# A change to a kernel

A Trainium2 kernel in raw Bass. Each change is traced through the code before it is run; then its result is given, and at the end why.

## The inputs

From the reference program:

~~~python
kernel_name = 'mk_dlrm_tower_d1_rec_r8_f8b1e9'
~~~

The reference program's inputs, by name, type and shape:

~~~text
dense_ctx: float32 [512, 16]
ids: int32 [512, 50]
tbl_0: float32 [1250, 16]
tbl_1: float32 [1000, 16]
tbl_2: float32 [125000, 16]
tbl_3: float32 [125000, 16]
tbl_4: float32 [1250, 16]
tbl_5: float32 [1000, 16]
tbl_6: float32 [1250, 16]
tbl_7: float32 [1000, 16]
tbl_8: float32 [125000, 16]
tbl_9: float32 [1000, 16]
tbl_10: float32 [12500, 16]
tbl_11: float32 [1250, 16]
tbl_12: float32 [125000, 16]
tbl_13: float32 [125000, 16]
tbl_14: float32 [12500, 16]
tbl_15: float32 [1000, 16]
tbl_16: float32 [125000, 16]
tbl_17: float32 [1000, 16]
tbl_18: float32 [12500, 16]
tbl_19: float32 [125000, 16]
tbl_20: float32 [1000, 16]
tbl_21: float32 [1250, 16]
tbl_22: float32 [125000, 16]
tbl_23: float32 [1250, 16]
tbl_24: float32 [1250, 16]
tbl_25: float32 [125000, 16]
tbl_26: float32 [1000, 16]
tbl_27: float32 [12500, 16]
tbl_28: float32 [1250, 16]
tbl_29: float32 [12500, 16]
tbl_30: float32 [125000, 16]
tbl_31: float32 [1000, 16]
tbl_32: float32 [12500, 16]
tbl_33: float32 [12500, 16]
tbl_34: float32 [12500, 16]
tbl_35: float32 [1000, 16]
tbl_36: float32 [125000, 16]
tbl_37: float32 [125000, 16]
tbl_38: float32 [125000, 16]
tbl_39: float32 [12500, 16]
tbl_40: float32 [1250, 16]
tbl_41: float32 [12500, 16]
tbl_42: float32 [1250, 16]
tbl_43: float32 [1250, 16]
tbl_44: float32 [12500, 16]
tbl_45: float32 [1250, 16]
tbl_46: float32 [1250, 16]
tbl_47: float32 [1250, 16]
tbl_48: float32 [1000, 16]
tbl_49: float32 [1000, 16]
W_top1: float32 [1241, 512]
b_top1: float32 [512]
W_top2: float32 [512, 256]
b_top2: float32 [256]
W_top3: float32 [256, 1]
~~~

## The kernel

This version passes the check below.

~~~python
import concourse.bass as bass
from concourse import mybir
from contextlib import ExitStack
BATCH = 512
FIELDS = 50
DIM = 16
P = 128
TILES = BATCH // P
HIDDEN1, HIDDEN2 = 512, 256
ROWS = [1250, 1000, 125000, 125000, 1250, 1000, 1250, 1000, 125000, 1000, 12500, 1250, 125000, 125000, 12500,
        1000, 125000, 1000, 12500, 125000, 1000, 1250, 125000, 1250, 1250, 125000, 1000, 12500, 1250, 12500,
        125000, 1000, 12500, 12500, 12500, 1000, 125000, 125000, 125000, 12500, 1250, 12500, 1250, 1250, 12500,
        1250, 1250, 1250, 1000, 1000]
HI = 125
SMALL = [f for f in range(FIELDS) if ROWS[f] == 1250] + [f for f in range(FIELDS) if ROWS[f] == 1000]
BIG = [f for f in range(FIELDS) if ROWS[f] > 1250]
ORDER = SMALL + BIG
NS, NB = len(SMALL), len(BIG)
GROUPS = [(0, 6), (6, 14), (14, 20), (20, 26)]
GROUP = 8
PIECES = [(0, 3), (3, 6)] + GROUPS[1:]
LO = [ROWS[f] // HI for f in SMALL]
LO_AT = [sum(LO[:s]) for s in range(NS + 1)]
HALF = BATCH // 2
STEPS = 2 * len(GROUPS)
SPREADS = [(3, 0, 0, GROUPS[3][0]), (4, 0, *GROUPS[3]), (8, 1, 0, NS)]
LOOKS = [0]
for _n in range(STEPS):
    LOOKS.append(LOOKS[-1] + LO[GROUPS[_n % len(GROUPS)][0]])
BLOCKS = 7
MID_B, HIGH_B, LOW_B = 0, 1, 2
K3 = 3 * DIM
KG = 6 * DIM
SLOTS = 11
MOVES = [(0, 11, 0, 11, 0, 11), (11, 22, 0, 11, 0, 22), (33, 33, 0, 11, 0, 33), (66, 44, 0, 6, 0, 44),
         (110, 10, 0, 10, 0, 1),
         (66, 10, 6, 5, 11, 17), (76, 5, 6, 5, 11, 12),
         (81, 10, 6, 5, 33, 39), (91, 5, 6, 5, 33, 34),
         (96, 14, 6, 5, 22, 28), (120, 5, 0, 5, 22, 23),
         (120, 5, 5, 5, 44, 45)]
DENSE_AT, DENSE_SLOT = 110, 10
SLOT_ROWS = [125] * 10 + [126]
SPF = 512 // FIELDS
FILLS = -(-P // SPF)
GRAM_BANKS = 5
DVE_FILLS = list(range(1, FILLS, 2))
ACT_FILLS = [k for k in range(FILLS) if k not in DVE_FILLS]
GROUPS_CUT = 2
PARTS_CUT = LO_AT[GROUPS[GROUPS_CUT][0]]
OH_RING = 3
ID_RING = 2
TURN = 8
ROUNDS = NB // TURN
def dlrm_tower(nc, a, out):
    f32, bf16, fp16, i32 = mybir.dt.float32, mybir.dt.bfloat16, mybir.dt.float16, mybir.dt.int32
    ALU = mybir.AluOpType
    ACT = mybir.ActivationFunctionType
    ctx = ExitStack()
    with ctx:
        def sb(name, shape, dt):
            return ctx.enter_context(nc.sbuf_tensor(name, shape, dt))
        def pb(name, shape, dt):
            return ctx.enter_context(nc.psum_tensor(name, shape, dt))
        def sem(name):
            return ctx.enter_context(nc.semaphore(name))
        id_scratch = nc.dram_tensor("id_scratch", (NS, BATCH), fp16, kind="Internal").ap()
        ids = sb("ids", [P, TILES, FIELDS], i32)
        ids_h = sb("ids_h", [P, TILES, NS], fp16)
        id_dense_mem = sb("id_dense_mem", [32 + DIM, BATCH], f32)
        id_rows = id_dense_mem[0:NS, 0:BATCH // 2].bitcast(fp16)
        dense_t = id_dense_mem[32:32 + DIM, :]
        id_all = sb("id_all", [HI, ID_RING, GROUP, HALF], fp16)
        iota_i = sb("iota_i", [HI, 18], i32)
        iota_f = sb("iota_f", [HI, 18], f32)
        ident = sb("ident", [P, P], f32)
        ident_b = sb("ident_b", [P, P], bf16)
        ident_h = sb("ident_h", [P, P], fp16)
        gram_mem = sb("gram_mem", [P, FIELDS * P], f32)
        gram = gram_mem[0:FIELDS, :].rearrange("i (j b) -> i j b", b=P)
        tbl = gram_mem[0:HI, 0:LO_AT[NS] * DIM].rearrange("p (l d) -> p l d", d=DIM)
        keep = (LO_AT[NS] - PARTS_CUT) * K3 // 2
        w1_mem = sb("w1_mem", [P, keep + SLOTS * HIDDEN1], f32)
        w1 = w1_mem[:, keep:].rearrange("p (s n) -> p s n", n=HIDDEN1)
        tbl3 = w1_mem[0:HI, 0:LO_AT[NS] * K3 // 2].bitcast(bf16).rearrange("p (l k) -> p l k", k=K3)
        W1_AFTER_ONE = LO_AT[GROUPS[1][0]] * K3 // 2 // HIDDEN1
        W1_OVER = -(-(PARTS_CUT * K3 // 2) // HIDDEN1)
        onehot = sb("onehot", [HI, OH_RING, GROUP, HALF], bf16)
        emb = sb("emb", [P, 2, NB, DIM], f32)
        emb3 = sb("emb3", [P, NB, BLOCKS, DIM], bf16)
        lhs = sb("lhs", [BLOCKS * DIM, TILES, FIELDS, P], bf16)
        rhs = sb("rhs", [KG, TILES, FIELDS, P], bf16)
        z = sb("z", [P, 2, SLOTS, P], f32)
        dense = sb("dense", [P, TILES, DIM], f32)
        warm = sb("warm", [1, 2], f32)
        w2 = sb("w2", [P, HIDDEN1 // P, HIDDEN2], f32)
        vec = sb("vec", [8, P], f32)
        vec_t = sb("vec_t", [P, 8], f32)
        h1 = sb("h1", [P, HIDDEN1 // P, P], f32)
        h2 = sb("h2", [P, HIDDEN2 // P, P], f32)
        y = sb("y", [P, TILES], f32)
        banks = [pb(f"banks{i}", [P, 2, 512], f32) for i in range(2)]
        bank = [banks[i // 2][:, i % 2, :] for i in range(4)]
        ps_tr = [pb(f"ps_tr{i}", [P, TURN, P], bf16) for i in range(2)]
        ps_h1_even = pb("ps_h1_even", [P, HIDDEN1 // P, P], f32)
        ps_h1 = [ps_h1_even[:, :, :], bank[3].rearrange("p (c b) -> p c b", b=P)]
        ps_h2 = pb("ps_h2", [P, 512], f32)
        def h1_at(t, c):
            return ps_h1[t % 2][:, c, :] if t < TILES - 1 else bank[c][:, 0:P]
        gram_banks = [*bank[0:2], *(x[:, :, :].rearrange("p k b -> p (k b)").bitcast(f32) for x in ps_tr)]
        gram_bank = [gram_banks + [ps_h2[:, :] if t < 2 else bank[2]] for t in range(TILES)]
        ps_ids = ps_tr[0][0:NS, 0:TILES, :].bitcast(fp16)
        ps_dense = ps_h1_even[0:DIM, :, :]
        ps_vec = ps_h2[:, 0:8]
        ids_in = sem("ids_in")
        tbl_in = [sem(f"tbl_in{c}") for c in range(len(PIECES))]
        warm_ok = sem("warm_ok")
        w1_in, w2_in, vec_in, dense_in = sem("w1_in"), sem("w2_in"), sem("vec_in"), sem("dense_in")
        ident_zero, ident_ok, ident_b_ok = sem("ident_zero"), sem("ident_ok"), sem("ident_b_ok")
        ident_h_ok = sem("ident_h_ok")
        iota_ok, iota_f_ok = sem("iota_ok"), sem("iota_f_ok")
        ids_h_ok, ids_turned, id_rows_ok = sem("ids_h_ok"), sem("ids_turned"), sem("id_rows_ok")
        id_scratch_ok = sem("id_scratch_ok")
        id_all_in = [sem(f"id_all_in{i}") for i in range(ID_RING)]
        high_ok, rest_ok, mid_ok, tbl3_ok = sem("high_ok"), sem("rest_ok"), sem("mid_ok"), sem("tbl3_ok")
        onehot_ok, onehot_used = sem("onehot_ok"), sem("onehot_used")
        look_copied = sem("look_copied")
        rows_in = [[sem(f"rows_in{t}_{r}") for r in range(ROUNDS)] for t in range(TILES)]
        e_high, e_rest, e_mid, emb3_ok = sem("e_high"), sem("e_rest"), sem("e_mid"), sem("emb3_ok")
        turned, left_ok, right_ok = sem("turned"), sem("left_ok"), sem("right_ok")
        left_in = [sem(f"left_in{i}") for i in range(len(SPREADS))]
        right_in = [sem(f"right_in{i}") for i in range(len(SPREADS))]
        right_big_in = [sem(f"right_big_in{t}") for t in range(TILES - 1)]
        gram_ok = sem("gram_ok")
        gram_out_act, gram_out_dve = sem("gram_out_act"), sem("gram_out_dve")
        z_in = [sem(f"z_in{t}") for t in range(TILES)]
        z_in_pool = sem("z_in_pool")
        dense_z = [sem(f"dense_z{t}") for t in range(TILES)]
        dense_turned, dense_t_ok, vec_turned, vec_t_ok = (sem("dense_turned"), sem("dense_t_ok"),
                                                          sem("vec_turned"), sem("vec_t_ok"))
        layer1, h1_ok, layer2, h2_ok = sem("layer1"), sem("h1_ok"), sem("layer2"), sem("h2_ok")
        layer3, y_ok, out_ok = sem("layer3"), sem("y_ok"), sem("out_ok")
        POOL_MOVES = 4
        Z_COUNT = 16 * len(MOVES)
        def looked(n):
            return banks[n % 2][:, :, :].rearrange("p k (s b) -> p (k s) b", b=HALF)
        def splits(t, r):
            return t + 1 if t < TILES - 1 else TILES + r
        def samples(k):
            return slice(SPF * k, min(SPF * (k + 1), P))
        def filled(t, k):
            n = min(SPF, P - SPF * k)
            return gram_bank[t][k % GRAM_BANKS][0:FIELDS, 0:n * FIELDS].rearrange("i (b j) -> i j b", b=n)
        def move(eng, done, t, row, rows, slot, slots, i, j):
            eng.dma_start(z[row:row + rows, t % 2, slot:slot + slots, :],
                          gram[i:i + rows, j:j + slots, :]).then_inc(done, 16)
        left_copies = [(3 * DIM, HIGH_B * DIM, DIM), (4 * DIM, HIGH_B * DIM, DIM), (5 * DIM, MID_B * DIM, DIM)]
        right_copies = [(0, DIM, 5 * DIM), (5 * DIM, MID_B * DIM, DIM)]
        def load_tables(eng, g, first_table=0, last_table=GROUP):
            for s in range(*PIECES[g])[first_table:last_table]:
                eng.dma_start(tbl[:, LO_AT[s]:LO_AT[s + 1], :],
                              a[f"tbl_{SMALL[s]}"].rearrange("(p l) d -> p l d", l=LO[s])).then_inc(tbl_in[g], 16)
        def table_rows(g):
            return slice(LO_AT[PIECES[g][0]], LO_AT[PIECES[g][1]])
        def parts_at(s):
            return (LO_AT[s] - PARTS_CUT) % LO_AT[NS]
        def parts_rows(g):
            at = parts_at(PIECES[g][0])
            return slice(at, at + LO_AT[PIECES[g][1]] - LO_AT[PIECES[g][0]])
        block = ctx.enter_context(nc.Block())
        @block.sync
        def _(sp):
            sp.dma_start(ids[:, :, :], a["ids"].rearrange("(p t) f -> p t f", t=TILES)).then_inc(ids_in, 16)
            load_tables(sp, 0)
            load_tables(sp, 2, 0, 4)
            sp.wait_ge(id_scratch_ok, 16)
            def spread_ids(n):
                if n >= ID_RING:
                    sp.wait_ge(onehot_ok, LOOKS[n - ID_RING + 1])
                half, (s0, s1) = n // len(GROUPS), GROUPS[n % len(GROUPS)]
                src = id_scratch[s0:s1, HALF * half:HALF * (half + 1)].rearrange("(o f) b -> o f b", o=1)
                sp.dma_start(id_all[:, n % ID_RING, 0:s1 - s0, :],
                             src.broadcast_to((HI, s1 - s0, HALF))).then_inc(id_all_in[n % ID_RING], 16)
            spread_ids(0)
            load_tables(sp, 2, 4)
            spread_ids(1)
            load_tables(sp, 3)
            load_tables(sp, 4)
            sp.dma_start(vec[0:4, :], a["b_top1"].rearrange("(c p) -> c p", p=P)).then_inc(vec_in, 16)
            sp.dma_start(vec[4:6, :], a["b_top2"].rearrange("(c p) -> c p", p=P)).then_inc(vec_in, 16)
            sp.dma_start(vec[6:8, :], a["W_top3"].rearrange("(c p) n -> c (p n)", p=P)).then_inc(vec_in, 16)
            sp.dma_start(dense[:, :, :], a["dense_ctx"].rearrange("(p t) d -> p t d", t=TILES)).then_inc(dense_in, 16)
            sp.dma_start(w1[:, W1_OVER:, :], a["w1_slots"][:, W1_OVER:, :]).then_inc(w1_in, 16)
            spread_ids(2)
            sp.dma_start(w2[:, :, :], a["W_top2"].rearrange("(c p) n -> p c n", p=P)).then_inc(w2_in, 16)
            def dense_to_z(t):
                sp.dma_start(z[DENSE_AT:DENSE_AT + DIM, t % 2, DENSE_SLOT, :],
                             dense_t[:, t * P:(t + 1) * P]).then_inc(dense_z[t], 16)
            def spread_left(i):
                steps, half, s0, s1 = SPREADS[i]
                sp.wait_ge(look_copied, 2 * steps)
                tiles = slice(2 * half, 2 * half + 2)
                for row, src, rows in left_copies:
                    sp.dma_start(lhs[row:row + rows, tiles, s0:s1, :],
                                 lhs[src:src + rows, tiles, s0:s1, :]).then_inc(left_in[i], 16)
            def spread_right(i):
                steps, half, s0, s1 = SPREADS[i]
                tiles = slice(2 * half, 2 * half + 2)
                sp.wait_ge(left_in[i], 16 * len(left_copies))
                for row, src, rows in right_copies:
                    sp.dma_start(rhs[row:row + rows, tiles, s0:s1, :],
                                 lhs[src:src + rows, tiles, s0:s1, :]).then_inc(right_in[i], 16)
            def shift_big(t):
                sp.wait_ge(left_ok, ROUNDS * (t + 1))
                sp.dma_start(rhs[:, t, NS:, :], lhs[DIM:, t, NS:, :]).then_inc(right_big_in[t], 16)
            def fill_z(t, first_move=0, last_move=len(MOVES)):
                sp.wait_ge(gram_out_act, len(ACT_FILLS) * (t + 1))
                sp.wait_ge(gram_out_dve, len(DVE_FILLS) * (t + 1))
                for m in MOVES[first_move:last_move]:
                    move(sp, z_in[t], t, *m)
            spread_ids(3)
            spread_left(0)
            spread_ids(4)
            spread_right(0)
            spread_ids(5)
            spread_left(1)
            shift_big(0)
            spread_right(1)
            spread_ids(6)
            sp.wait_ge(dense_t_ok, 1)
            dense_to_z(0)
            dense_to_z(1)
            sp.wait_ge(onehot_used, LOOKS[len(GROUPS) + 1])
            sp.dma_start(w1[:, 0:W1_AFTER_ONE, :], a["w1_slots"][:, 0:W1_AFTER_ONE, :]).then_inc(w1_in, 16)
            fill_z(0, 0, 5)
            spread_ids(7)
            fill_z(0, 5, 8)
            sp.wait_ge(onehot_used, LOOKS[len(GROUPS) + GROUPS_CUT])
            sp.dma_start(w1[:, W1_AFTER_ONE:W1_OVER, :],
                         a["w1_slots"][:, W1_AFTER_ONE:W1_OVER, :]).then_inc(w1_in, 16)
            fill_z(0, 8)
            shift_big(1)
            spread_left(2)
            fill_z(1, 0, 4)
            spread_right(2)
            fill_z(1, 4)
            for t in range(2, TILES):
                if t < TILES - 1:
                    shift_big(t)
                sp.wait_ge(layer1, 4 * (t - 1))
                dense_to_z(t)
                fill_z(t, 0 if t < TILES - 1 else POOL_MOVES)
            sp.wait_ge(y_ok, TILES)
            sp.dma_start(out.rearrange("(p t) o -> p (t o)", t=TILES), y[:, :]).then_inc(out_ok, 16)
            sp.wait_ge(out_ok, 16)
        @block.gpsimd
        def _(pool):
            pool.memset(ident[:, :], 0.0).then_inc(ident_zero, 1)
            pool.iota(iota_i[:, 0:10], pattern=[[1, 10]], base=0, channel_multiplier=10)
            pool.iota(iota_i[:, 10:18], pattern=[[1, 8]], base=0, channel_multiplier=8).then_inc(iota_ok, 1)
            pool.wait_ge(ident_zero, 1)
            pool.affine_select(out=ident[:, :], in_=ident[:, :], compare_op=ALU.not_equal, fill=1.0, base=0,
                               pattern=[[-1, P]], channel_multiplier=1).then_inc(ident_ok, 1)
            pool.wait_ge(ids_in, 16)
            for t in range(TILES):
                if t >= 2:
                    pool.wait_ge(emb3_ok, t - 1)
                for k, f in enumerate(BIG):
                    pool.indirect_dma_start(
                        out=emb[:, t % 2, k, :], out_offset=None, in_=a[f"tbl_{f}"],
                        in_offset=bass.IndirectOffsetOnAxis(ap=ids[:, t, NS + k:NS + k + 1], axis=0),
                    ).then_inc(rows_in[t][k // TURN], 16)
            pool.wait_ge(layer1, 4 * (TILES - 2))
            pool.wait_ge(gram_out_act, len(ACT_FILLS) * TILES)
            pool.wait_ge(gram_out_dve, len(DVE_FILLS) * TILES)
            for m in MOVES[:POOL_MOVES]:
                move(pool, z_in_pool, TILES - 1, *m)
        @block.scalar
        def _(act):
            act.wait_ge(warm_ok, 1)
            act.activation(warm[:, 1:2], warm[:, 0:1], ACT.Copy)
            load_tables(act, 1)
            act.wait_ge(id_rows_ok, 1)
            act.dma_start(id_scratch, id_rows).then_inc(id_scratch_ok, 16)
            def high_part(g):
                act.wait_ge(tbl_in[g], 16 * (PIECES[g][1] - PIECES[g][0]))
                act.activation(tbl3[:, parts_rows(g), HIGH_B * DIM:(HIGH_B + 1) * DIM], tbl[:, table_rows(g), :],
                               ACT.Copy).then_inc(high_ok, 1)
            def middle_part(g):
                act.wait_ge(rest_ok, g + 1)
                act.activation(tbl3[:, parts_rows(g), MID_B * DIM:(MID_B + 1) * DIM], tbl[:, table_rows(g), :],
                               ACT.Copy).then_inc(mid_ok, 1)
            def copy_looked(n):
                act.wait_ge(onehot_used, LOOKS[n + 1])
                half, (s0, s1) = n // len(GROUPS), GROUPS[n % len(GROUPS)]
                for side in range(2):
                    tables = (s1 - s0 - side + 1) // 2
                    act.activation(lhs[0:K3, 2 * half:2 * half + 2, s0 + side:s1:2, :].rearrange("k t s p -> k s t p"),
                                   looked(n)[64 * side:64 * side + K3, 0:tables, :]
                                   .rearrange("k s (t p) -> k s t p", p=P), ACT.Copy).then_inc(look_copied, 1)
            def copy_turned(t, r):
                act.wait_ge(turned, ROUNDS * t + r + 1)
                rows, bank_at = (BLOCKS * DIM, r % 2) if t < TILES - 1 else (KG, 0)
                act.activation(lhs[0:rows, t, NS + TURN * r:NS + TURN * (r + 1), :],
                               ps_tr[bank_at][0:rows, :, :], ACT.Copy).then_inc(left_ok, 1)
            def gram_out(t):
                if t >= 1:
                    act.wait_ge(z_in[t - 1], Z_COUNT)
                for k in ACT_FILLS:
                    act.wait_ge(gram_ok, FILLS * t + k + 1)
                    act.activation(gram[:, :, samples(k)], filled(t, k), ACT.Copy).then_inc(gram_out_act, 1)
            high_part(0)
            high_part(1)
            middle_part(0)
            middle_part(1)
            high_part(2)
            for n in range(len(GROUPS)):
                if n >= 1:
                    copy_looked(n - 1)
                if n + 2 < len(PIECES):
                    middle_part(n + 2)
                if n + 3 < len(PIECES):
                    high_part(n + 3)
            copy_turned(0, 0)
            copy_looked(3)
            copy_turned(0, 1)
            copy_turned(0, 2)
            copy_looked(4)
            gram_out(0)
            copy_looked(5)
            copy_turned(1, 0)
            copy_turned(1, 1)
            copy_looked(6)
            copy_turned(1, 2)
            gram_out(1)
            copy_looked(7)
            for t in (2, 3):
                for r in range(ROUNDS):
                    copy_turned(t, r)
                gram_out(t)
        @block.vector
        def _(dve):
            dve.memset(warm[:, 0:1], 0.0).then_inc(warm_ok, 1)
            dve.wait_ge(ident_ok, 1)
            dve.tensor_copy(ident_h[:, :], ident[:, :]).then_inc(ident_h_ok, 1)
            dve.wait_ge(ids_in, 16)
            dve.tensor_copy(ids_h[:, :, :], ids[:, :, 0:NS]).then_inc(ids_h_ok, 1)
            dve.tensor_copy(ident_b[:, :], ident[:, :]).then_inc(ident_b_ok, 1)
            dve.wait_ge(iota_ok, 1)
            dve.tensor_copy(iota_f[:, :], iota_i[:, :]).then_inc(iota_f_ok, 1)
            dve.wait_ge(ids_turned, 1)
            dve.tensor_copy(id_rows.rearrange("f (t p) -> f t p", p=P), ps_ids).then_inc(id_rows_ok, 1)
            def copy_dense_vec():
                dve.wait_ge(dense_turned, 1)
                dve.tensor_copy(dense_t.rearrange("d (t p) -> d t p", p=P), ps_dense).then_inc(dense_t_ok, 1)
                dve.wait_ge(vec_turned, 1)
                dve.tensor_copy(vec_t[:, :], ps_vec).then_inc(vec_t_ok, 1)
            def rest(g):
                dve.wait_ge(high_ok, g + 1)
                dve.tensor_tensor(tbl[:, table_rows(g), :], tbl[:, table_rows(g), :],
                                  tbl3[:, parts_rows(g), HIGH_B * DIM:(HIGH_B + 1) * DIM],
                                  ALU.subtract).then_inc(rest_ok, 1)
            def low_part(g):
                dve.wait_ge(mid_ok, g + 1)
                dve.tensor_tensor(tbl3[:, parts_rows(g), LOW_B * DIM:(LOW_B + 1) * DIM], tbl[:, table_rows(g), :],
                                  tbl3[:, parts_rows(g), MID_B * DIM:(MID_B + 1) * DIM],
                                  ALU.subtract).then_inc(tbl3_ok, 1)
            def fields_of(t, r):
                k = slice(0, NB) if t < TILES - 1 else slice(TURN * r, TURN * (r + 1))
                e = emb[:, t % 2, k, :]
                n = NB if t < TILES - 1 else TURN
                return e, e.rearrange("p f (o d) -> p f o d", o=1).broadcast_to((P, n, 2, DIM)), emb3[:, k, :, :]
            def split_high(t, r=ROUNDS - 1):
                e, twice, e3 = fields_of(t, r)
                for q in (range(ROUNDS) if t < TILES - 1 else [r]):
                    dve.wait_ge(rows_in[t][q], 16 * TURN)
                if t >= 1:
                    dve.wait_ge(turned, ROUNDS * (t - 1) + r + 1)
                dve.tensor_copy(e3[:, :, 3:5, :], twice).then_inc(e_high, 1)
                dve.wait_ge(e_high, splits(t, r))
                dve.tensor_copy(e3[:, :, HIGH_B, :], e3[:, :, 3, :])
                dve.tensor_tensor(e, e, e3[:, :, 3, :], ALU.subtract).then_inc(e_rest, 1)
            def split_rest(t, r=ROUNDS - 1):
                e, twice, e3 = fields_of(t, r)
                dve.wait_ge(e_rest, splits(t, r))
                dve.tensor_copy(e3[:, :, 5:7, :], twice).then_inc(e_mid, 1)
                dve.wait_ge(e_mid, splits(t, r))
                dve.tensor_copy(e3[:, :, MID_B, :], e3[:, :, 5, :])
                dve.tensor_tensor(e3[:, :, LOW_B, :], e, e3[:, :, 5, :], ALU.subtract).then_inc(emb3_ok, 1)
            def copy_right(r):
                dve.wait_ge(turned, ROUNDS * (TILES - 1) + r + 1)
                dve.tensor_copy(rhs[:, TILES - 1, NS + TURN * r:NS + TURN * (r + 1), :],
                                ps_tr[1][0:KG, :, :]).then_inc(right_ok, 1)
            def compare(n, first_lo=0, last_lo=None):
                half, g = n // len(GROUPS), n % len(GROUPS)
                s0, s1 = GROUPS[g]
                dve.wait_ge(id_all_in[n % ID_RING], 16 * (n // ID_RING + 1))
                base = 0 if LO[s0] == 10 else 10
                for lo in range(LO[s0])[first_lo:last_lo]:
                    c = LOOKS[n] + lo
                    if c >= OH_RING:
                        dve.wait_ge(onehot_used, c - OH_RING + 1)
                    dve.tensor_scalar(onehot[:, c % OH_RING, 0:s1 - s0, :], id_all[:, n % ID_RING, 0:s1 - s0, :],
                                      iota_f[:, base + lo:base + lo + 1], None, ALU.is_equal).then_inc(onehot_ok, 1)
                    if lo == 4 and n + 2 < len(PIECES):
                        rest(n + 2)
                if n + 2 < len(PIECES):
                    low_part(n + 2)
            def gram_out(t):
                if t >= 1:
                    dve.wait_ge(z_in[t - 1], Z_COUNT)
                for k in DVE_FILLS:
                    dve.wait_ge(gram_ok, FILLS * t + k + 1)
                    dve.tensor_copy(gram[:, :, samples(k)], filled(t, k)).then_inc(gram_out_dve, 1)
            def relu1(t):
                if t >= 1:
                    dve.wait_ge(layer2, t)
                for c in range(HIDDEN1 // P):
                    dve.wait_ge(layer1, 4 * t + (c + 1 if t == TILES - 1 else 4))
                    dve.tensor_scalar(h1[:, c, :], h1_at(t, c), vec_t[:, c:c + 1], 0.0, ALU.add, ALU.max
                                      ).then_inc(h1_ok, 1)
            def relu2(t):
                dve.wait_ge(layer2, t + 1)
                if t >= 1:
                    dve.wait_ge(layer3, t)
                for c in range(HIDDEN2 // P):
                    dve.tensor_scalar(h2[:, c, :], ps_h2[:, c * P:(c + 1) * P], vec_t[:, 4 + c:5 + c], 0.0,
                                      ALU.add, ALU.max).then_inc(h2_ok, 1)
            def copy_y(t):
                dve.wait_ge(layer3, t + 1)
                dve.tensor_copy(y[:, t:t + 1], ps_h2[:, 2 * P:2 * P + 1]).then_inc(y_ok, 1)
            dve.wait_ge(iota_f_ok, 1)
            rest(0)
            rest(1)
            low_part(0)
            low_part(1)
            compare(0)
            compare(1)
            compare(2)
            copy_dense_vec()
            compare(3, 0, 2)
            split_high(0)
            compare(3, 2, 4)
            split_rest(0)
            compare(3, 4)
            compare(4)
            compare(5, 0, 8)
            gram_out(0)
            compare(5, 8)
            compare(6, 0, 1)
            split_high(1)
            compare(6, 1, 3)
            split_rest(1)
            compare(6, 3)
            compare(7, 0, 7)
            gram_out(1)
            compare(7, 7)
            split_high(2)
            split_rest(2)
            relu1(0)
            relu2(0)
            split_high(3, 0)
            split_rest(3, 0)
            copy_y(0)
            gram_out(2)
            copy_right(0)
            split_high(3, 1)
            split_rest(3, 1)
            copy_right(1)
            split_high(3, 2)
            split_rest(3, 2)
            copy_right(2)
            relu1(1)
            gram_out(3)
            relu2(1)
            copy_y(1)
            relu1(2)
            relu2(2)
            copy_y(2)
            relu1(3)
            relu2(3)
            copy_y(3)
        @block.tensor
        def _(pe):
            pe.wait_ge(ident_h_ok, 1)
            pe.wait_ge(ids_h_ok, 1)
            for t in range(TILES):
                last = pe.transpose(ps_ids[:, t, :], ids_h[:, t, :], ident_h[:, :])
            last.then_inc(ids_turned, 1)
            pe.wait_ge(ident_b_ok, 1)
            pe.wait_ge(id_rows_ok, 1)
            def turn_dense_vec():
                pe.wait_ge(dense_in, 16)
                for t in range(TILES):
                    last = pe.transpose(ps_dense[:, t, :], dense[:, t, :], ident[:, :])
                last.then_inc(dense_turned, 1)
                pe.wait_ge(vec_in, 48)
                pe.transpose(ps_vec, vec[:, :], ident[0:8, 0:8]).then_inc(vec_turned, 1)
            def turn(t, r):
                pe.wait_ge(emb3_ok, splits(t, r))
                n = ROUNDS * t + r
                e3 = emb3[:, :, :, :].rearrange("p f k d -> p f (k d)")
                if t < TILES - 1:
                    if n >= 1:
                        pe.wait_ge(left_ok, n - 1 if r > 0 else n)
                    for k in range(TURN):
                        last = pe.transpose(ps_tr[r % 2][0:BLOCKS * DIM, k, :], e3[:, TURN * r + k, :], ident_b[:, :])
                else:
                    pe.wait_ge(left_ok, n)
                    if r > 0:
                        pe.wait_ge(right_ok, r)
                    for side in range(2):
                        for k in range(TURN):
                            last = pe.transpose(ps_tr[side][0:KG, k, :],
                                                e3[:, TURN * r + k, DIM * side:DIM * side + KG], ident_b[:, :])
                last.then_inc(turned, 1)
            def look(n, first_lo=0, last_lo=None):
                s0, s1 = GROUPS[n % len(GROUPS)]
                pe.wait_ge(tbl3_ok, n % len(GROUPS) + 2)
                if n >= 2:
                    pe.wait_ge(look_copied, 2 * (n - 1))
                for lo in range(LO[s0])[first_lo:last_lo]:
                    c = LOOKS[n] + lo
                    pe.wait_ge(onehot_ok, c + 1)
                    for s in range(s0, s1):
                        e, side = (s - s0) // 2, (s - s0) % 2
                        last = pe.matmul(looked(n)[64 * side:64 * side + K3, e, :],
                                         lhsT=tbl3[:, parts_at(s) + lo, :], rhs=onehot[:, c % OH_RING, s - s0, :],
                                         start=lo == 0 and e % 2 == 0,
                                         stop=lo == LO[s0] - 1 and (e % 2 == 1 or s >= s1 - 2))
                    last.then_inc(onehot_used, 1)
            def gram_banks_free(tiles):
                pe.wait_ge(gram_out_dve, len(DVE_FILLS) * tiles)
                pe.wait_ge(gram_out_act, len(ACT_FILLS) * tiles)
            def operands_in(t):
                pe.wait_ge(z_in[t], Z_COUNT if t < TILES - 1 else Z_COUNT - 16 * POOL_MOVES)
                if t == TILES - 1:
                    pe.wait_ge(z_in_pool, 16 * POOL_MOVES)
                    gram_banks_free(TILES)
                pe.wait_ge(dense_z[t], 16)
                pe.wait_ge(w1_in, 48)
                if t >= 2:
                    pe.wait_ge(h1_ok, 4 * (t - 1))
            def product(t, c, s):
                r = SLOT_ROWS[s]
                done = pe.matmul(h1_at(t, c), lhsT=w1[0:r, s, c * P:(c + 1) * P], rhs=z[0:r, t % 2, s, :],
                                 start=s == 0, stop=s == SLOTS - 1)
                if s == SLOTS - 1:
                    done.then_inc(layer1, 1)
            def first(t, chunks):
                if 0 in chunks:
                    operands_in(t)
                for c in chunks:
                    for s in range(SLOTS):
                        product(t, c, s)
            def gram_tile(t, looked):
                for i, (_, half, _, _) in enumerate(SPREADS):
                    if half == t // 2:
                        pe.wait_ge(left_in[i], 16 * len(left_copies))
                        pe.wait_ge(right_in[i], 16 * len(right_copies))
                pe.wait_ge(left_ok, ROUNDS * (t + 1))
                if t < TILES - 1:
                    pe.wait_ge(right_big_in[t], 16)
                else:
                    pe.wait_ge(right_ok, ROUNDS)
                pe.wait_ge(look_copied, 2 * looked)
                gram_banks_free(t)
                for k in range(FILLS):
                    k0 = k - GRAM_BANKS
                    if k0 in DVE_FILLS:
                        pe.wait_ge(gram_out_dve, len(DVE_FILLS) * t + DVE_FILLS.index(k0) + 1)
                    elif k0 in ACT_FILLS:
                        pe.wait_ge(gram_out_act, len(ACT_FILLS) * t + ACT_FILLS.index(k0) + 1)
                    for n, b in enumerate(range(SPF * k, min(SPF * (k + 1), P))):
                        last = pe.matmul(gram_bank[t][k % GRAM_BANKS][0:FIELDS, n * FIELDS:(n + 1) * FIELDS],
                                         lhsT=lhs[0:KG, t, :, b], rhs=rhs[:, t, :, b], start=True, stop=True)
                    last.then_inc(gram_ok, 1)
            def second(t):
                pe.wait_ge(h1_ok, 4 * (t + 1))
                pe.wait_ge(w2_in, 16)
                if t == 0:
                    pe.wait_ge(vec_t_ok, 1)
                else:
                    pe.wait_ge(y_ok, t)
                for c in range(HIDDEN2 // P):
                    for k in range(HIDDEN1 // P):
                        last = pe.matmul(ps_h2[:, c * P:(c + 1) * P], lhsT=w2[:, k, c * P:(c + 1) * P],
                                         rhs=h1[:, k, :], start=k == 0, stop=k == HIDDEN1 // P - 1)
                last.then_inc(layer2, 1)
            def third(t):
                pe.wait_ge(h2_ok, 2 * (t + 1))
                for c in range(HIDDEN2 // P):
                    last = pe.matmul(ps_h2[:, 2 * P:2 * P + 1], lhsT=h2[:, c, :], rhs=vec_t[:, 6 + c:7 + c],
                                     start=c == 0, stop=c == HIDDEN2 // P - 1)
                last.then_inc(layer3, 1)
            look(0)
            look(1)
            turn_dense_vec()
            look(2)
            look(3, 0, 6)
            turn(0, 0)
            look(3, 6)
            turn(0, 1)
            look(4, 0, 4)
            turn(0, 2)
            look(4, 4)
            look(5, 0, 5)
            gram_tile(0, 5)
            look(5, 5)
            gram_banks_free(1)
            look(6, 0, 3)
            turn(1, 0)
            turn(1, 1)
            look(6, 3)
            turn(1, 2)
            look(7, 0, 4)
            first(0, [0])
            gram_tile(1, 7)
            look(7, 4)
            gram_banks_free(2)
            first(0, [1])
            turn(2, 0)
            first(0, [2])
            turn(2, 1)
            first(0, [3])
            turn(2, 2)
            second(0)
            first(1, [0])
            third(0)
            gram_tile(2, STEPS)
            gram_banks_free(3)
            turn(3, 0)
            first(1, [1])
            turn(3, 1)
            first(1, [2, 3])
            turn(3, 2)
            first(2, [0])
            gram_tile(3, STEPS)
            second(1)
            first(2, [1])
            third(1)
            first(2, [2, 3])
            first(3, [0])
            second(2)
            first(3, [1])
            third(2)
            first(3, [2, 3])
            second(3)
            third(3)
def slot_rows():
    def pair(i, j):
        x, y = sorted((ORDER[i], ORDER[j]))
        return x * FIELDS - x * (x + 1) // 2 + y - x - 1
    where, placed = [], set()
    for row, rows, slot, slots, i, j in MOVES:
        for r in range(rows):
            for c in range(slots):
                if i + r < j + c and (i + r, j + c) not in placed:
                    placed.add((i + r, j + c))
                    where.append((slot + c, row + r, pair(i + r, j + c)))
    assert len(placed) == FIELDS * (FIELDS - 1) // 2
    return where + [(DENSE_SLOT, DENSE_AT + d, FIELDS * (FIELDS - 1) // 2 + d) for d in range(DIM)]
_INS = ["dense_ctx", "ids"] + [f"tbl_{f}" for f in range(FIELDS)] + ["w1_slots", "b_top1", "W_top2", "b_top2", "W_top3"]
def kernel(**inputs):
    import numpy as _np
    import concourse.bacc as _bacc
    from concourse import mybir as _mybir
    from concourse.bass_utils import run_bass_kernel_spmd as _run
    given = {name: _np.asarray(x) for name, x in inputs.items()}
    given["ids"] = given["ids"][:, ORDER]
    w1 = given["W_top1"]
    slots = _np.zeros((P, SLOTS, HIDDEN1), w1.dtype)
    where = _np.array(slot_rows())
    slots[where[:, 1], where[:, 0]] = w1[where[:, 2]]
    given["w1_slots"] = slots
    nc = _bacc.Bacc("TRN2", target_bir_lowering=False, num_devices=1)
    arrays, aps = {}, {}
    for name in _INS:
        x = _np.ascontiguousarray(given[name])
        arrays[f"in_{name}"] = x
        aps[name] = nc.dram_tensor(f"in_{name}", x.shape, _mybir.dt.from_np(x.dtype), kind="ExternalInput").ap()
    out = nc.dram_tensor("out_0", (BATCH, 1), _mybir.dt.float32, kind="ExternalOutput").ap()
    dlrm_tower(nc, aps, out)
    r = _run(nc, [arrays], core_ids=[0])
    return r.results[0]["out_0"]
~~~

## The check

Each version is built for the chip and then run in the instruction-level simulator with its race detector on. The run must end, and the outputs must be finite and agree with the reference within bounds. A version can fail by a data race, a semaphore race, a deadlock, NaN or inf, wrong values, a read of memory that it has not written, or a refusal by the build. The simulator fills memory that was never written with NaN and refuses most reads of bytes that still belong to an earlier tile.

## Change 1, to the kernel above

~~~diff
--- before.py
+++ after.py
@@ -239,10 +239,10 @@
                          a["w1_slots"][:, W1_AFTER_ONE:W1_OVER, :]).then_inc(w1_in, 16)
             fill_z(0, 8)
             shift_big(1)
+            fill_z(1, 0, 8)
             spread_left(2)
-            fill_z(1, 0, 4)
+            fill_z(1, 8)
             spread_right(2)
-            fill_z(1, 4)
             for t in range(2, TILES):
                 if t < TILES - 1:
                     shift_big(t)
@@ -451,9 +451,8 @@
             compare(6, 1, 3)
             split_rest(1)
             compare(6, 3)
-            compare(7, 0, 7)
+            compare(7)
             gram_out(1)
-            compare(7, 7)
             split_high(2)
             split_rest(2)
             relu1(0)
@@ -613,25 +612,27 @@
             look(6, 3)
             turn(1, 2)
             look(7, 0, 4)
+            look(7, 4, 6)
             first(0, [0])
+            look(7, 6)
             gram_tile(1, 7)
-            look(7, 4)
+            first(0, [1])
+            first(0, [2])
             gram_banks_free(2)
-            first(0, [1])
             turn(2, 0)
-            first(0, [2])
+            first(0, [3])
             turn(2, 1)
-            first(0, [3])
             turn(2, 2)
+            first(1, [0])
             second(0)
-            first(1, [0])
+            gram_tile(2, STEPS)
             third(0)
-            gram_tile(2, STEPS)
+            first(1, [1])
             gram_banks_free(3)
             turn(3, 0)
-            first(1, [1])
+            first(1, [2])
             turn(3, 1)
-            first(1, [2, 3])
+            first(1, [3])
             turn(3, 2)
             first(2, [0])
             gram_tile(3, STEPS)
~~~

### Trace

1. Hunks in order.
 - SP: `fill_z(1, 0, 8)` moves before `spread_left(2)`, then `fill_z(1, 8)`, then `spread_right(2)`. Touches z half 1, `z_in[1]`, `left_in[2]`, `right_in[2]`, and lhs/rhs tiles 2 and 3.
 - DVE: `compare(7)` runs whole before `gram_out(1)`. Touches the `onehot` ring, `onehot_ok`, `gram_out_dve`.
 - PE, look 7: cut into lo 0-3, 4-5, then `first(0, [0])`, then lo 6-7, all before `gram_tile(1, 7)`.
 - PE, layer 1 of tile 0: chunks 1 and 2 go before `gram_banks_free(2)`, chunk 3 between `turn(2, 0)` and `turn(2, 1)`. Bank `ps_h1_even`, `layer1`.
 - PE, later: `first(1, [0])` goes before `second(0)`; `gram_tile(2, STEPS)` goes before `third(0)`; `first(1, [1])` before `gram_banks_free(3)`; chunks 2 and 3 of tile 1 are split around `turn(3, 1)`. Touches `bank[3]`, `ps_h2`, `layer2`, `layer3`.

2. Constants. There are 14 tables of 1250 rows and 12 of 1000, so NS = 26, NB = 24, ROUNDS = 3. LOOKS = 0, 10, 20, 28, 36, 46, 56, 64, 72. FILLS = 13, with DVE_FILLS = 1,3,5,7,9,11 (6) and ACT_FILLS the other 7. Z_COUNT = 192.

3. Does the whole `compare(7)` block DVE? It issues c = 64..71 with `dve.wait_ge(onehot_used, c - OH_RING + 1)`. The last, c = 71, needs 69. PE runs `look(7, 0, 4)` to 68 and `look(7, 4, 6)` to 70 before `first(0, [0])`. PE at c = 69 needs `onehot_ok` 70, which DVE issues once used is 67. So 69 is met without any z DMA, and DVE reaches `gram_out(1)`.

4. Does `first(0, [0])` between the look pieces read bytes still being replaced, or wait for ever? It waits `z_in[0]` 192, `dense_z[0]` 16 and `w1_in` 48. The last w1 DMA needs `onehot_used` at LOOKS[6] = 56, reached by look 5. Look 7's parts lie in the region before `keep`, since its group is at or past GROUPS_CUT, so w1 does not cover them. The accumulations sit in `ps_h1_even` against `banks[1]`, in different banks. Nothing fails here.

5. SP hunk: `fill_z(1, 0, 8)` waits `gram_out_act` 14 and `gram_out_dve` 12. Does `gram_tile(1, 7)` need spread 2? SPREADS[2] has half 1, while tile 1 uses half 0; it needs `right_big_in[1]`, and `shift_big(1)` is issued before. It needs `look_copied` 14, given by `copy_looked(6)`, which stands ahead of ACT's `gram_out(1)`. Both gram_out(1) copies wait only `z_in[0]` 192, already issued. The fill is reached. `spread_left(2)` then waits `look_copied` 16; ACT's `copy_looked(7)` needs used 72, supplied by `look(7, 6)` before the gram. No cycle there.

6. Chunks 1 and 2 of tile 0 before `gram_banks_free(2)`: they write `ps_h1_even`, which is not among `gram_bank[1]` (bank[0], bank[1], both ps_tr, ps_h2). Its earlier reader, the `ps_dense` copy, is ordered by `dense_t_ok`, then `dense_z[0]`. `turn(2, 0)`, which rewrites ps_tr, still follows `gram_banks_free(2)`.

7. `first(1, [0])` writes `bank[3]`, half of look 7's `banks[1]`, which ACT reads in `copy_looked(7)`. Is it ordered? `turn(2, 2)` has n = 8 and waits `left_ok` 7. The seventh increment comes from `copy_turned(2, 0)`, after `copy_looked(7)` on ACT, whose queue the Trainium skill's PSUM page calls strict FIFO. That turn still precedes the product. In addition `z_in[1]` 192 now includes moves issued after `spread_left(2)`'s wait for 16. The access is ordered.

8. `second(0)` writes ps_h2 after `gram_banks_free(2)` and waits `h1_ok` 4. DVE reaches `relu1(0)` after `split_rest(2)`, and `layer1` is 4 after chunk 3. Then `relu2(0)` raises `h2_ok` to 2. Nothing stops this.

9. Can `gram_tile(2, STEPS)` finish before `third(0)`? Entry: `left_ok` 9, `right_big_in[2]`, spread 2, `look_copied` 16 and `gram_banks_free(2)` are all reachable; SP's `shift_big(2)` follows `spread_right(2)`. Fills k = 0..4 need no ring wait. k = 5 has k0 = 0, an ACT fill: `gram_out_act` 14 + 1 = 15; ACT's `gram_out(2)` needs `z_in[1]` 192 and `gram_ok` 27, so it passes. k = 6 has k0 = 1, a DVE fill: `pe.wait_ge(gram_out_dve, len(DVE_FILLS) * t + DVE_FILLS.index(k0) + 1)` = 12 + 0 + 1 = 13.

10. Who gives the thirteenth `gram_out_dve`? Only DVE's `gram_out(2)`. The unchanged DVE order is `relu2(0)`, `split_high(3, 0)`, `split_rest(3, 0)`, `copy_y(0)`, `gram_out(2)`. `copy_y(0)` starts with `dve.wait_ge(layer3, t + 1)`, that is 1. `layer3` is raised only by `third`, and the first call, `third(0)`, now stands after `gram_tile(2, STEPS)` on PE.
 So PE at k = 6 waits for DVE's 13, while DVE waits for `layer3` 1, which PE has not issued. No other engine increments either semaphore. TensorE's reorder window only pulls weight loads ahead, so `third(0)`'s matmuls cannot overtake.

11. Might DVE be held before `copy_y(0)` instead? `split_high(3, 0)` waits its rows and `turned` 7; Pool's tile-3 gathers wait `emb3_ok` 2, and `turn(2, 0)` gives `turned` 7. It passes, and DVE arrives at the `layer3` wait.

12. Remaining places: `first(1, [1])` and the chunk 2/3 splits use `bank[3]` only, apart from ps_tr and the tile-2 gram banks, which stop at bank[2]. They lie beyond the stall.

13. Forecast: the accesses up to the stall have ordering lines, so no race is expected first. The cycle between `gram_tile(2)`'s seventh fill and `copy_y(0)` does not depend on timing; it should be met on every schedule, leaving PE, DVE and then SP waiting for ever.

Verdict before the run: it deadlocks (chance of passing: 2 in 100).

### Result

The version deadlocked.

~~~text
DeadlockException: Deadlock detected!
simulate(): machine quiescent with 48 timeline(s) still parked — deadlock:
  core 0 I-168: parked on SemWait { wait: SyncWait { sync_type: semaphore, id: 159, ant_name: Some("gram_out_act"), wait_mode: sem_ge_imm, wait_value: Some(21), wait_reg: None }, receive_overhead_ns: 0 }
  core 0 I-2127: parked on SemWait { wait: SyncWait { sync_type: semaphore, id: 160, ant_name: Some("gram_out_dve"), wait_mode: sem_ge_imm, wait_value: Some(13), wait_reg: None }, receive_overhead_ns: 29 }
~~~

## Trying a fix

Steps 9 and 10 found this: `gram_out_dve` 13 is PE's seventh tile-2 fill, stuck behind `copy_y(0)`; `gram_out_act` 21 is SP's `fill_z(2)`, downstream. DVE must drain tile 2 before needing `layer3`; moving `copy_y(0)` there keeps the change's PE order. Only two of 48 parked waits are printed.

~~~diff
--- before.py
+++ after.py
@@ -460,6 +460,6 @@
             split_high(3, 0)
             split_rest(3, 0)
+            gram_out(2)
             copy_y(0)
-            gram_out(2)
             copy_right(0)
             split_high(3, 1)
~~~

`gram_out(2)` needs only `z_in[1]` and `gram_ok`, so PE can finish `gram_tile(2, STEPS)` and issue `third(0)`, which releases `copy_y(0)`. Tile 2's gram never uses `ps_h2`, and `second(1)` still waits `y_ok` 1 before rewriting it. `copy_right(0)` follows and PE needs no `right_ok` before `third(0)`. The remaining risk is a hidden race in the split layer-1 chunks; their `bank[3]` accesses appear ordered, so a pass is likely. Chance of passing: 92 in 100.

The patched version passed the check.

The run confirms that the cycle is gone and that no second fault hid behind it in the simulator; the patched version was not run on a chip. The patch cures the fault and keeps the change's PE order, but `copy_y(0)` now waits behind all of tile 2's DVE fills. Moving `third(0)` back before `gram_tile(2, STEPS)` would serve too. "DVE must drain tile 2" overstates: fills 9 and 11 release no later fill.

## Why change 1 failed

The rule comes from the code: each engine issues its own list in order, so two waits that each need an increment queued behind the other never end. Before the change `third(0)` stood ahead of `gram_tile(2, STEPS)`, which protected these lines. A chip would hang as well; the Trainium skill's page on debugging hangs names unsatisfiable semaphore waits as a usual cause.

The trace in hindsight. The forecast was right, for the right cause. Steps 9 and 10 decided it, and they hold.
Step 5 is false in "Both gram_out(1) copies wait only `z_in[0]` 192": each fill also waits for `gram_ok` of 13 + k + 1, which `gram_tile(1, 7)` supplies, so the step's result stands.
The patched version passes with the moved looks, fills and products of steps 3 to 8 and 12 all kept, which settles those doubts in simulation for the hunks together, not for each alone.
Step 13 lists PE, DVE and SP; by the code ACT and Pool park too, on `gram_ok` 33 and `layer1` 8.

To carry over. When a producer of a ring-limited stream is moved ahead of another step on one engine, check on the draining engine that no wait for that later step, direct or through another engine, stands before a drain that one of the stream's fills waits for, starting at the first fill that reuses a bank.
